# A change to a kernel

A Trainium2 kernel in raw Bass. Each change is traced through the code before it is run; then its result is given, and at the end why.

## The inputs

From the reference program:

~~~python
kernel_name = 'mk_pixart_resid_d2_seqx_r4_76b3ec'
~~~

The reference program's inputs, by name, type and shape:

~~~text
x: float32 [1, 2048, 256]
ctx_1024: float32 [1, 1601, 256]
condB_tau: float32 [1]
fside_BxS2_0: float32 [1, 1601]
condB_pt: float32 [1]
_lenS2: int32 [1]
L0_xcond_Wq: float32 [256, 256]
L0_xcond_bq: float32 [256]
L0_xcond_Wk: float32 [256, 256]
L0_xcond_bk: float32 [256]
L0_xcond_Wv: float32 [256, 256]
L0_xcond_bv: float32 [256]
L0_xcond_Wo: float32 [256, 256]
L0_xcond_bo: float32 [256]
L0_ffn_router_w: float32 [8, 256]
L0_ffn_router_b: float32 [8]
L0_ffn_expert_w: float32 [8, 256, 256]
L0_ffn_expert_b: float32 [8, 256]
L1_xcond_W_a: float32 [256, 256]
L1_xcond_W_c: float32 [256, 512]
L1_ffn_slot_init: float32 [64, 256]
L1_ffn_w1: float32 [512, 128]
L1_ffn_b1: float32 [128]
L1_ffn_w2: float32 [128, 64]
L1_ffn_b2: float32 [64]
L1_ffn_tau: float32 [1]
L1_ffn_Wih: float32 [768, 256]
L1_ffn_Whh: float32 [768, 256]
L1_ffn_bih: float32 [768]
L1_ffn_bhh: float32 [768]
L1_ffn_wq: float32 [256, 64]
L1_ffn_bq: float32 [64]
L1_ffn_wk: float32 [256, 64]
L1_ffn_bk: float32 [64]
L1_ffn_wv: float32 [256, 256]
L1_ffn_bv: float32 [256]
L1_ffn_ln_g: float32 [256]
L1_ffn_ln_b: float32 [256]
L1_ffn_wvp: float32 [256, 256]
L1_ffn_bvp: float32 [256]
L1_ffn_wo: float32 [256, 256]
L1_ffn_bo: float32 [256]
~~~

## The kernel

This version passes the check below. Parts that the changes do not touch are left out, as marked.

~~~python
# ... lines 1 to 3 stand in the diff
F32 = mybir.dt.float32
BF16 = mybir.dt.bfloat16
I32 = mybir.dt.int32
ALU = mybir.AluOpType
ACT = mybir.ActivationFunctionType
AX = mybir.AxisListType
P = 128
T, D = 2048, 256
S = 1601
H, E = 16, 16
KT = D // P
CT = 512
NC = T // CT
TT = CT // P
HG = 4
NG = H // HG
ST = (S + P - 1) // P
LAST = S - (ST - 1) * P
NX = 8
NE = 2 * TT * NX // 4
W = 256
NS, TOPK = 64, 8
DQ, DH = 64, 128
QUARTERS = 4
SPLIT = (S + QUARTERS - 1) // QUARTERS
QUARTER_START = [min(q * SPLIT, S - SPLIT) for q in range(QUARTERS)]
# ... lines 30 to 35 stand in the diff
DELTA_ROW = 96
MAX_ROW = 99
ROWS = 101
START = ([("L", 0), ("C", 0), ("K", 0), ("T", 0), ("Q", 0), ("D", 0)] + [("V", i) for i in range(2)] + [("K", 1)]
         + [("V", i) for i in range(2, 4)] + [("K", 2)] + [("V", i) for i in range(4, 6)] + [("K", 3)]
         + [("V", i) for i in range(6, ST)] + [("L", 1), ("M", 0), ("T", 1), ("L", 2), ("Q", 1), ("T", 2), ("W", 0),
# ... lines 42 to 53 stand in the diff
def units_of(k):
    per = NG * UNITS
# ... lines 56 to 61 stand in the diff
    with ExitStack() as ctx:
        def sb(name, shape, dt=F32):
            return ctx.enter_context(nc.sbuf_tensor(name, shape, dt))
        def ps(name, shape, dt=F32):
            return ctx.enter_context(nc.psum_tensor(name, shape, dt))
        def sem(name):
            return ctx.enter_context(nc.semaphore(name))
        q_parts = nc.dram_tensor("q_parts", (3, D, T + CT), BF16, kind="Internal").ap()
        k_parts = nc.dram_tensor("k_parts", (3, D, S), BF16, kind="Internal").ap()
        x3_dram = nc.dram_tensor("x3", (T, D), F32, kind="Internal").ap().rearrange("(a p) d -> p a d", p=P)
        x_dram = io["x"].rearrange("(a p) d -> p a d", p=P)
        xres = sb("xres", [P, TT, D])
        kst_raw = sb("k_stack", [P, H * S // 2 + 8])
        kst = kst_raw[:, 0:H * S // 2].bitcast(BF16).rearrange("p (h s) -> p h s", h=H)
        qst = sb("q_stack", [P, NG, HG, CT], BF16)
        v_sb = sb("v_heads", [P, ST, H, 32])
        probs_raw = sb("probs", [P, 2 * HG * CT])
        probs = probs_raw[:].rearrange("p (b h t) -> p b h t", b=2, h=HG)
        ctxT = probs_raw[:, 0:KT * S].rearrange("p (k s) -> p k s", k=KT)
        expert_w = sb("expert_w", [P, KT, NX * D])
# ... lines 82 to 84 left out
        att = attc_raw[:, 0:2 * CT].rearrange("p (t d) -> p t d", t=TT)
        attT = attc_raw[:, 2 * CT:4 * CT].rearrange("p (k n) -> p k n", k=KT)
        o_raw = sb("o_unnormed", [P, CT])
        scratch = sb("scratch", [P, CT])
        wo_rows = sb("wo_rows", [P, KT, D])
        alphaT_raw = sb("alphaT", [P, T])
        alphaT = alphaT_raw[0:NS + 1, :]
# ... lines 92 to 95 left out
        xb = sb("xb", [P, TT, D])
        xn = sb("xn", [P, TT, D + 1])
        xnT = sb("xnT", [P, KT, CT])
        work = sb("work", [P, TT, W])
        work2 = sb("work2", [P, TT, W])
        hT = sb("hT", [P, CT])
        q32 = work[:].rearrange("p t w -> p (t w)").rearrange("p (m n) -> p m n", m=2)
        rest = work2[:].rearrange("p t w -> p (t w)").rearrange("p (m n) -> p m n", m=2)
        ident = sb("ident", [P, P])
        z_inv = sb("z_inv", [P, TT, HG])
        iota_w = scratch[:, W:2 * W]
        keep = sb("keep", [P, W])
# ... lines 108 to 112 left out
        win_k = sb("win_k", [P, KT, W])
# ... lines 114 to 116 left out
        w1 = sb("w1", [P, 2 * KT, DH])
        w2 = sb("w2", [DH, NS])
        rw = sb("router_w", [P, KT, NX])
        rb = sb("router_b", [P, NX])
        rank = sb("rank", [P, NX])
        eb = sb("expert_b_tiles", [TT * NX, TT, D])
        bo0 = sb("bo0", [P, D])
        bv0 = scratch[:, 0:D]
        b2 = sb("b2", [P, NS])
        b1 = sb("b1", [P, 1])
        hbias = sb("hbias", [P, 1])
# ... lines 128 to 136 left out
        aT = work2[:].rearrange("p (k a) w -> p k (a w)", k=KT)
        ones_sb = xres[:].rearrange("p t d -> p (t d)")[0:H, :].bitcast(BF16)
        mx = sb("mx", [P, QUARTERS, HG * TT])
        mxc = sb("mxc", [P, HG * TT])
        mrow = sb("mrow", [HG * TT, 2, P], BF16)
# ... lines 142 to 147 left out
        lg8 = sb("lg8", [P, TT, NX])
        ex8 = sb("ex8", [P, TT, NX])
        hot8 = sb("hot8", [P, TT, NX])
        st4 = sb("st4", [P, 8, TT])
        gateT = sb("gateT", [TT * NX, P])
# ... lines 153 to 155 left out
        lg, lgr, elg, alpha = (work[:].rearrange("p t w -> p (t w)")[:, TT * NS * i:TT * NS * (i + 1)]
                               .rearrange("p (t n) -> p t n", t=TT) for i in range(4))
        top8 = sb("top8", [P, TT, TOPK])
        slot_acc = sb("slot_acc", [NS, D + 1])
        at = [0]
# ... lines 161 to 181 left out
        att_sT = late(NS, NS)
        svo = late(NS + 1, D)
# ... lines 184 to 200 stand in the diff
            p_nmax p_exp p_attn p_attT_ps p_attT p_comm p_var p_rstd p_y p_yT_ps p_yT p_sv p_svb p_svT_ps p_svT
            p_svo p_svo_sb out_psum out_ready out_stored""".split()
        s = {n: sem(n) for n in names}
        ctx_loaded = [sem(f"ctx_loaded{i}") for i in range(ST // 3)]
        w_loaded = [sem(f"w_loaded{i}") for i in range(3)]
        parts_stored = [[sem(f"parts_stored{b}_{m}") for m in range(KT)] for b in range(2)]
        q_loaded = [sem(f"q_loaded{g}") for g in range(NG)]
        m_loaded = [sem(f"m_loaded{g}") for g in range(NG)]
# ... lines 209 to 226 stand in the diff
            (wc[:], io["L1_W_cT"].rearrange("(k p) n -> p k n", p=P)),
            (w1[:], io["w1"].rearrange("(k p) n -> p k n", p=P)),
            (w2[:], io["w2"]),
# ... lines 230 to 254 left out
        def block_cols(kind, i):
            return k_cols[i][1] if kind == "K" else CT
        def wait_stored(eng, b, m):
            eng.wait_ge(parts_stored[b % 2][m], 16 * (b // 2 + 1))
# ... lines 259 to 265 stand in the diff
        def _(sp):
            def load_w(i, name):
# ... lines 268 to 273 left out
            sp.dma_start(xa[:], x_dram[:, 0:TT, :]).then_inc(x_start[0], 16)
# ... lines 275 to 289 left out
            def store(b, kind, i):
                at_col, n = k_cols[i] if kind == "K" else (CT * i, CT)
                dst = k_parts if kind == "K" else q_parts
# ... lines 293 to 305 left out
            for b, (kind, i) in enumerate(BLOCKS):
# ... lines 307 to 309 left out
                if BLOCKS[b] == LAST_K:
# ... lines 311 to 317 left out
                    sp.dma_start(q_parts[:, :, T:T + CT], q_parts[:, :, 0:CT]).then_inc(s["q0_copied"], 16)
            sp.wait_ge(s["fills_set"], 1)
            for dst, src in wo_loads + eb_loads:
                sp.dma_start(dst, src).then_inc(s["ld_fill"], 16)
            for b in (N_BLOCKS - 2, N_BLOCKS - 1):
                for m in range(KT):
                    wait_stored(sp, b, m)
            sp.wait_ge(s["q0_copied"], 16)
# ... lines 326 to 351 stand in the diff
                sp.dma_start(dst, src).then_inc(s["ld_slot"], 16)
            sp.wait_ge(s["x3_stored"], 16 * NC)
            sp.dma_start(x_end, x3_dram).then_inc(s["x_end_loaded"], 16)
# ... lines 355 to 358 left out
            for g in range(NG):
                sp.wait_ge(q_loaded[g], 96 * (NC + (g < 3)))
            sp.wait_ge(m_loaded[0], 32 * (NC + 1))
# ... lines 362 to 364 left out
        def _(pool):
# ... lines 366 to 394 left out
            def behind(c, k):
                if k == 4:
                    pool.wait_ge(s["x_loaded"], 16 * (c + 1))
                    pool.tensor_tensor(xres[:], xres[:], bo0[:].unsqueeze(1).broadcast_to((P, TT, D)), ALU.add)\
                        .then_inc(s["xres_ready"], 1)
                if k in LN_SLOTS:
                    rsqrt(NC + 3 * c + LN_SLOTS.index(k) + 1)
            def chunk(c, first):
                for k in range(SLOTS):
# ... lines 404 to 410 stand in the diff
            pool.wait_ge(s["p_var"], 1)
            pool.tensor_scalar(small[:, 9:10], small[:, 8:9], 1e-5, None, ALU.add)
# ... lines 413 to 415 left out
        def _(act):
            for dst, src in ((ident[:], io["c_ident"]), (bv0[:], io["L0_bv"].partition_broadcast(P))):
                act.dma_start(dst, src).then_inc(s["ld_early"], 16)
# ... lines 419 to 426 left out
            def block_hi(b, kind, i):
                n = block_cols(kind, i)
                bias, scale = (qk_bias[:, 1, :], 1.0) if kind == "K" else (qk_bias[:, 0, :], tau[:, 2:3])
                for m in range(KT):
# ... lines 431 to 436 left out
                    act.activation(part_bufs[b % 2][:, m, 0, 0:n], ps_e[m][:, 0:n], ACT.Identity,
                                   bias=bias[:, m:m + 1], scale=scale).then_inc(s["blk_hi"], 1)
            act.wait_ge(s["masks_ready"], 1)
            for kind, i in START:
# ... lines 441 to 455 left out
                if kind == "W":
                    act.wait_ge(s["win_psum"], 1)
                    act.copy(win_k[:], ps_x[:].rearrange("p (k w) -> p k w", k=KT))
                    act.copy(win_v[:], ps_o[:].rearrange("p (k w) -> p k w", k=KT)).then_inc(s["win_copied"], 1)
            def exps(c, k):
                n = rows_of(k % ST)
                need(act, s["pv_done"], SLOTS * c + k - 1)
                for h in range(HG):
                    act.wait_ge(s["qk_ready"], SLOTS * HG * c + HG * k + h + 1)
# ... lines 465 to 476 stand in the diff
                if k == 9:
                    take_xnT(("t1a", "t1b"), c)
                if k == 11:
                    act.wait_ge(s["lg8_ready"], c + 1)
# ... lines 481 to 487 stand in the diff
                    act.wait_ge(s["negmax_ready"], c + 1)
                    act.activation(tail[:], st4[:, 0, :], ACT.Exp, bias=neg_big[:, 0:1])
                    for t in range(TT):
                        last = act.activation(work2[:, t, :], work[:, t, :], ACT.Exp, bias=st4[:, 0, t:t + 1],
                                              accum_out=rowsum[:, t:t + 1])
                    last.then_inc(s["rowsum_ready"], 1)
# ... lines 494 to 510 stand in the diff
                        last = act.activation(elg[:, t, :], lg[:, t, :], ACT.Exp, bias=st4[:, 1, t:t + 1])
# ... lines 512 to 518 stand in the diff
                    if st == 1 and (g or not first):
                        take_o(c, g - 1)
                    exps(c, k)
# ... lines 522 to 528 stand in the diff
                behind(NC - 1, k)
# ... lines 530 to 532 left out
            act.activation(gate_n, gate_n, ACT.Tanh).then_inc(s["p_n"], 1)
# ... lines 534 to 537 left out
        def _(pe):
            def project(b, kind, i):
                at_col, n = k_cols[i] if kind == "K" else (0, CT)
                src, w = (ctxT, 0) if kind == "K" else (xnT, 2)
# ... lines 542 to 547 left out
                for m in range(KT):
                    if b:
                        pe.wait_ge(s["blk_hi"], KT * (b - 1) + m + 1)
                    for k in range(KT):
# ... lines 552 to 570 stand in the diff
                    project(BLOCKS.index((kind, i)), kind, i)
# ... lines 572 to 608 left out
            pe.wait_ge(s["ld_ones"], 16 * NG)
            pe.wait_ge(s["v_taken"], ST)
            for v in range(UNITS + LEAD):
# ... lines 612 to 666 stand in the diff
                    bank_free(pe, name, c)
# ... lines 668 to 676 stand in the diff
                    xnT_there(("t1a", "t1b"), c)
# ... lines 678 to 703 stand in the diff
                    xnT_there(("t2a", "t2b"), c)
                    for i in range(2):
                        name = f"score{i}"
                        bank_free(pe, name, c)
# ... lines 708 to 793 stand in the diff
                wait_taken(pe, name, NC - 1)
            def transpose_slots(src, ready, done):
# ... lines 796 to 836 left out
        def _(dve):
# ... lines 838 to 887 left out
            def stats(src):
# ... lines 889 to 892 left out
                for t in range(TT):
                    last = dve.bn_aggr(mv[:, t, :], bst[:, t, :])
                last.then_inc(s["var_ready"], 1)
            def normal(src, n):
                dve.wait_ge(s["rstd_ready"], n)
                for t in range(TT):
# ... lines 899 to 921 stand in the diff
                if kind == "L":
                    x_chunk = (xa, xb)[i % 2]
# ... lines 924 to 935 left out
                if kind == "M":
                    masks()
# ... lines 938 to 982 stand in the diff
                    top = st4[:, 2, :].unsqueeze(2).broadcast_to((P, TT, NX))
                    dve.tensor_tensor(hot8[:], lg8[:], top, ALU.is_equal)
                    dve.drain()
                    dve.tensor_tensor(lg8[:], lg8[:], top, ALU.subtract).then_inc(s["lg8_ready"], 1)
# ... lines 987 to 1001 left out
                if k == 20:
# ... lines 1003 to 1010 stand in the diff
                    stats(xb)
                if k == 29:
                    normal(xb, NC + 3 * c + 2)
                if k == 32:
# ... lines 1015 to 1022 stand in the diff
                    dve.tensor_reduce(st4[:, 6, :], work[:], AX.X, ALU.max)
# ... lines 1024 to 1026 left out
                if k == 33:
# ... lines 1028 to 1033 left out
                    for t in range(TT):
                        last = dve.scalar_tensor_tensor(out=work[:, t, :], in0=work2[:, t, :], scalar=st4[:, 6, t:t + 1],
                                                        in1=gauss[:], op0=ALU.mult, op1=ALU.mult)
                    last.then_inc(s["a_ready"], 1)
                if k == 37:
                    wait_taken(dve, "z0", c)
                    wait_taken(dve, "z1", c)
                    dve.tensor_tensor(xres[:], xb[:], work[:], ALU.add).then_inc(s["x3_ready"], 1)
                    stats(xres)
                if k == 38:
# ... lines 1044 to 1051 stand in the diff
                    for t in range(TT):
                        dve.max(top8[:, t, :], lg[:, t, :])
                    dve.drain()
                    dve.tensor_scalar(st4[:, 1, :], top8[:, :, 0], -1.0, None, ALU.mult).then_inc(s["lg_ready"], 1)
# ... lines 1056 to 1059 left out
                if k == 43:
# ... lines 1061 to 1067 left out
                    dve.drain()
                    dve.tensor_tensor(alpha, elg, st4[:, 5, :].unsqueeze(2).broadcast_to((P, TT, NS)), ALU.mult)\
# ... lines 1070 to 1076 stand in the diff
                    g, st = k // ST, k % ST
# ... lines 1078 to 1098 stand in the diff
            dve.wait_ge(s["ld_slot"], 16 * len(slot_loads))
            dve.tensor_scalar(small[:, 0:1], slot_acc[:, D:D + 1], 1e-8, None, ALU.add)
# ... lines 1101 to 1103 left out
            dve.tensor_scalar(vec, slot_acc[:, 0:D], small[:, 1:2], None, ALU.mult).then_inc(s["p_si"], 1)
# ... lines 1105 to 1162 left out
def kernel(**inputs):
# ... lines 1164 to 1189 left out
    io = {k: nc.dram_tensor(f"in_{k}", a.shape, _mybir.dt.from_np(a.dtype), kind="ExternalInput").ap() for k, a in arrays.items()}
    io["out"] = nc.dram_tensor("out_0", (T, D), _mybir.dt.float32, kind="ExternalOutput").ap()
# ... lines 1192 to 1194 left out
~~~

## The check

Each version is built for the chip and then run in the instruction-level simulator with its race detector on. The run must end, and the outputs must be finite and agree with the reference within bounds. A version can fail by a data race, a semaphore race, a deadlock, NaN or inf, wrong values, a read of memory that it has not written, or a refusal by the build. The simulator fills memory that was never written with NaN and refuses most reads of bytes that still belong to an earlier tile. The race detector takes semaphore waits and drains, with what follows from them, as order. Queue order serves between TensorE's matmuls and transposes, except in the row-tile case below; on another engine it does not order a compute instruction's write after an earlier compute instruction's read, whatever the distance. It also counts as data races, when nothing orders them, two engines on one PSUM bank and 32-partition quadrant, reads included; two matmuls from different row tiles of one tiling mode into one bank and quadrant; and two Pool instructions in which different Q7 cores both read or both write the same 16 partitions, the cores being counted from each operand's start partition. A wait on an engine's compute instruction covers its earlier compute instructions. Most reads of SBUF or PSUM bytes last written under another tensor's name are refused, padding included.

## Change 1, to the kernel above

~~~diff
--- before.py
+++ after.py
@@ -1,3 +1,4 @@
+import itertools
 from contextlib import ExitStack
 import concourse.bass as bass
 from concourse import mybir
@@ -30,6 +31,7 @@
 UNITS = TT * HG * QUARTERS
 SLOTS = NG * ST
 LEAD = 14
+RING = 3
 SHIFT = 1
 BIG = 1.0e9
 PART_GROUPS = ((0, 0, 3), (3, 1, 2), (5, 2, 1))
@@ -42,12 +44,10 @@
             ("L", 3), ("Q", 2), ("T", 3), ("Q", 3)])
 LAST_K = ("K", ST // 4)
 BLOCKS = [step for step in START if step[0] in "KQ"]
-JOBS = (["ota", "otb", "y0", "y1", "t1a", "t1b", "router"] + [f"e{i}" for i in range(4)] + ["gateT"] + [f"e{i}" for i in range(4, 8)]
-        + ["gb0", "gb1"] + [f"e{i}" for i in range(8, 16)]
-        + ["t2a", "t2b", "score0", "score1", "aTa", "aTb", "z0", "z1", "t3a", "t3b", "h", "logits", "slots", "alphaT"])
-JOB = {name: i for i, name in enumerate(JOBS)}
-USES = len(JOBS) // 2
-assert len(JOBS) % 2 == 0
+BEHIND = {3: ["ota", "otb"], 5: ["y0"], 6: ["y1"], 9: ["t1a", "t1b"], 10: ["router"],
+          **{11 + i: [f"e{i}"] for i in range(8)}, 15: ["gateT", "e4"], 19: ["gb0", "gb1"],
+          **{20 + i: [f"e{8 + i}"] for i in range(8)}, 30: ["t2a", "t2b"], 31: ["score0", "score1"], 34: ["aTa", "aTb"],
+          35: ["z0"], 36: ["z1"], 39: ["t3a", "t3b"], 40: ["h"], 41: ["logits"], 44: ["slots", "alphaT"]}
 def need(eng, sem, value):
     if not (isinstance(value, int) and value <= 0):
         eng.wait_ge(sem, value)
@@ -56,6 +56,21 @@
     return [divmod(UNITS + LEAD + v, UNITS) for v in range(per * k // SLOTS, per * (k + 1) // SLOTS)]
 def max_end(k):
     return next((j for j, u in units_of(k % SLOTS) if u == UNITS - 1), None)
+def job_numbers():
+    order = [("m", 0)]
+    for c in range(NC):
+        for k in range(SLOTS):
+            g, st = divmod(k, ST)
+            if c:
+                order += [(name, c - 1) for name in BEHIND.get(k - SHIFT, [])]
+            if st == 2 and (c or g):
+                order.append(("o", NG * c + g - 1))
+            if max_end(k - 1) is not None:
+                order.append(("m", NG * c + max_end(k - 1)))
+    order.append(("o", NG * NC - 1))
+    order += [(name, NC - 1) for k in range(SLOTS) for name in BEHIND.get(k, [])]
+    return {job: i for i, job in enumerate(order)}
+JOB = job_numbers()
 def rows_of(st):
     return LAST if st == ST - 1 else P
 def build(nc, io):
@@ -184,17 +199,17 @@
         small = late(NS, 16)
         x_end = probs_raw[:].rearrange("p (a d) -> p a d", d=D)
         ps_e = [ps(f"ps_e{i}", [P, CT]) for i in range(2)]
-        ps_m = ps("ps_m", [P, 4, CT])
+        ps_m = ps("ps_m", [P, RING + 2, CT])
         ps_o = ps("ps_o", [P, CT])
-        ps_x = ps("ps_x", [P, CT])
+        ps_x = ps_m[:, RING + 1, :]
         names = """ld_const ld_early ld_cond ld_encwin ld_expert ld_delta ld_delta_k ld_ones ld_fill ld_k ld_slot
             x_loaded x3_stored x_end_loaded
             fills_set consts_set v_ones_set q0_copied delta_hi delta_parts window_start masks_ready
             blk_psum blk_hi blk_parts v_psum v_taken
             var_ready rstd_ready xn_ready xnT_psum xnT_ready
             win_psum win_copied hb_psum hb_ready mean_ready
-            max_ready max_taken mx_ready mT_ready mrow_ready
-            qk_ready exp_done pv_done o_taken o_turned att_ready
+            max_ready max_taken mx_ready
+            qk_ready exp_done pv_done o_taken
             xres_ready lg8_ready ex8_ready gate_ready negmax_ready rowsum_ready a_ready x3_ready
             lg_ready elg_ready alpha_ready
             p_si p_siT_ps p_siT p_gi p_rz p_sig p_npre p_n p_snew p_snT_ps p_snT p_qkv p_qkT p_lg
@@ -209,18 +224,18 @@
         x_start = [sem(f"x_start{i}") for i in range(2)]
         bank_filled = [sem(f"bank_filled{b}") for b in range(2)]
         bank_taken = [sem(f"bank_taken{b}") for b in range(2)]
-        def bank(job):
-            return ps_m[:, 2 + JOB[job] % 2, :]
+        def bank(job, c):
+            return ps_m[:, RING + JOB[job, c] % 2, :]
         def bank_free(eng, job, c):
-            need(eng, bank_taken[JOB[job] % 2], USES * c + JOB[job] // 2)
-        def filled(mm, job):
-            mm.then_inc(bank_filled[JOB[job] % 2], 1)
+            need(eng, bank_taken[JOB[job, c] % 2], JOB[job, c] // 2)
+        def filled(mm, job, c):
+            mm.then_inc(bank_filled[JOB[job, c] % 2], 1)
         def wait_filled(eng, job, c):
-            eng.wait_ge(bank_filled[JOB[job] % 2], USES * c + JOB[job] // 2 + 1)
-        def taken(ins, job):
-            ins.then_inc(bank_taken[JOB[job] % 2], 1)
+            eng.wait_ge(bank_filled[JOB[job, c] % 2], JOB[job, c] // 2 + 1)
+        def taken(ins, job, c):
+            ins.then_inc(bank_taken[JOB[job, c] % 2], 1)
         def wait_taken(eng, job, c):
-            eng.wait_ge(bank_taken[JOB[job] % 2], USES * c + JOB[job] // 2 + 1)
+            eng.wait_ge(bank_taken[JOB[job, c] % 2], JOB[job, c] // 2 + 1)
         block = ctx.enter_context(nc.Block())
         const_loads = [
             (iota_w[:], io["c_iota"].partition_broadcast(P)), (rank[:], io["c_rank"].partition_broadcast(P)),
@@ -259,7 +274,7 @@
         def load_q(eng, g, chunk):
             for j, part, n in PART_GROUPS:
                 for i in range(n):
-                    src = q_parts[part, HG * E * g:HG * E * (g + 1), bass.ds(chunk * CT, CT)]
+                    src = q_parts[part, HG * E * g:HG * E * (g + 1), chunk * CT:chunk * CT + CT]
                     eng.dma_start(qst[16 * (j + i):16 * (j + i) + 16, g, :, :], src.rearrange("(h e) t -> e h t", h=HG))\
                        .then_inc(q_loaded[g], 16)
         @block.sync
@@ -326,26 +341,26 @@
             sp.wait_ge(s["blk_psum"], KT * N_BLOCKS)
             for k in range(KT):
                 sp.dma_start(expert_w[:, k, :], io["expert_wT"][k]).then_inc(s["ld_expert"], 16)
-            sp.wait_ge(s["mrow_ready"], 1)
+            wait_taken(sp, "m", 0)
             def load_m(g):
                 for a in range(2):
                     sp.dma_start(qst[MAX_ROW + a:MAX_ROW + a + 1, g, :, :], mrow[:, a, :]).then_inc(m_loaded[g], 16)
             def store_x3(c):
                 sp.wait_ge(s["x3_ready"], c + 1)
-                sp.dma_start(x3_dram[:, bass.ds(c * TT, TT), :], xres[:]).then_inc(s["x3_stored"], 16)
+                sp.dma_start(x3_dram[:, c * TT:c * TT + TT, :], xres[:]).then_inc(s["x3_stored"], 16)
             def chunk_loads(c, behind):
                 for g in range(NG):
-                    sp.wait_ge(s["mrow_ready"], NG * c + g + 2)
+                    wait_taken(sp, "m", NG * c + g + 1)
                     load_m((g + 1) % NG)
                     load_q(sp, (g + 3) % NG, c if g == 0 else c + 1)
                     if g == NG - 1:
                         if behind:
                             store_x3(c - 1)
                             sp.wait_ge(s["x3_stored"], 16 * c)
-                        sp.dma_start(xres[:], x_dram[:, bass.ds(c * TT, TT), :]).then_inc(s["x_loaded"], 16)
+                        sp.dma_start(xres[:], x_dram[:, c * TT:c * TT + TT, :]).then_inc(s["x_loaded"], 16)
             load_m(0)
             chunk_loads(0, False)
-            with sp.Fori(1, NC) as c:
+            for c in range(1, NC):
                 chunk_loads(c, True)
             store_x3(NC - 1)
             for dst, src in slot_loads:
@@ -404,7 +419,7 @@
                     if not first:
                         behind(c - 1, k - SHIFT)
             chunk(0, True)
-            with pool.Fori(1, NC) as c:
+            for c in range(1, NC):
                 chunk(c, False)
             for k in range(SLOTS):
                 behind(NC - 1, k)
@@ -465,12 +480,13 @@
                     act.activation(probs[0:n, k % 2, h, :], ps_e[h % 2][0:n, :], ACT.Exp).then_inc(s["exp_done"], 1)
             def take_o(c, g):
                 act.wait_ge(s["pv_done"], SLOTS * c + ST * (g + 1))
-                need(act, s["att_ready"], NG * c + g)
+                if NG * c + g:
+                    wait_filled(act, "o", NG * c + g - 1)
                 act.copy(o_raw[:], ps_o[:]).then_inc(s["o_taken"], 1)
             def take_xnT(names, c, dst=xnT):
                 for k, name in enumerate(names):
                     wait_filled(act, name, c)
-                    taken(act.copy(dst[:, k, :], bank(name)), name)
+                    taken(act.copy(dst[:, k, :], bank(name, c)), name, c)
             def behind(c, k):
                 if k == 3:
                     take_xnT(("ota", "otb"), c, attT)
@@ -481,7 +497,7 @@
                     act.activation(ex8[:], lg8[:], ACT.Exp).then_inc(s["ex8_ready"], 1)
                 if k == 15:
                     wait_filled(act, "gateT", c)
-                    taken(act.copy(gateT[:], bank("gateT")[0:TT * NX, 0:P]), "gateT")
+                    taken(act.copy(gateT[:], bank("gateT", c)[0:TT * NX, 0:P]), "gateT", c)
                 if k == 30:
                     take_xnT(("t2a", "t2b"), c)
                 if k == 32:
@@ -494,17 +510,17 @@
                 if k == 34:
                     for kk, name in enumerate(("aTa", "aTb")):
                         wait_filled(act, name, c)
-                        taken(act.copy(aT[:, kk, :], bank(name)), name)
+                        taken(act.copy(aT[:, kk, :], bank(name, c)), name, c)
                 if k in (35, 36):
                     name = f"z{k - 35}"
                     wait_filled(act, name, c)
                     taken(act.activation(work[:, 2 * (k - 35):2 * (k - 35) + 2, :].rearrange("p a w -> p (a w)"),
-                                         bank(name), ACT.Tanh), name)
+                                         bank(name, c), ACT.Tanh), name, c)
                 if k == 39:
                     take_xnT(("t3a", "t3b"), c)
                 if k == 40:
                     wait_filled(act, "h", c)
-                    taken(act.activation(hT[:], bank("h"), ACT.Gelu, bias=hbias[:, 0:1]), "h")
+                    taken(act.activation(hT[:], bank("h", c), ACT.Gelu, bias=hbias[:, 0:1]), "h", c)
                 if k == 42:
                     act.wait_ge(s["lg_ready"], c + 1)
                     for t in range(TT):
@@ -512,7 +528,7 @@
                     last.then_inc(s["elg_ready"], 1)
                 if k == 44:
                     wait_filled(act, "alphaT", c)
-                    taken(act.copy(alphaT[0:NS, bass.ds(c * CT, CT)], bank("alphaT")[0:NS, :]), "alphaT")
+                    taken(act.copy(alphaT[0:NS, c * CT:c * CT + CT], bank("alphaT", c)[0:NS, :]), "alphaT", c)
             def chunk(c, first):
                 for k in range(SLOTS):
                     g, st = k // ST, k % ST
@@ -522,7 +538,7 @@
                     if not first:
                         behind(c - 1, k - SHIFT)
             chunk(0, True)
-            with act.Fori(1, NC) as c:
+            for c in range(1, NC):
                 chunk(c, False)
             take_o(NC, -1)
             for k in range(SLOTS):
@@ -552,19 +568,19 @@
                         mm = pe.matmul(ps_e[m][:, 0:n], wqkv[:, w, k, P * m:P * m + P], src[:, k, at_col:at_col + n],
                                        start=(k == 0), stop=(k == KT - 1))
                     mm.then_inc(s["blk_psum"], 1)
-            def max_unit(u, c, j, banks=2):
+            def max_unit(u, c, j):
                 g, n1 = j % NG, NG * c + j
                 t, h, q = u // (QUARTERS * HG), (u // QUARTERS) % HG, u % QUARTERS
                 if u == 0:
                     pe.wait_ge(q_loaded[j % NG], 96 * (c + j // NG + 1))
-                need(pe, s["max_taken"], UNITS * n1 + u + 1 - banks)
-                pe.matmul(ps_m[:, u % 2 if banks == 2 else (UNITS * n1 + u) % banks, 0:SPLIT], qst[0:MAX_ROW, g, h, P * t:P * t + P],
+                need(pe, s["max_taken"], UNITS * n1 + u + 1 - RING)
+                pe.matmul(ps_m[:, (UNITS * n1 + u) % RING, 0:SPLIT], qst[0:MAX_ROW, g, h, P * t:P * t + P],
                           kst[0:MAX_ROW, HG * g + h, QUARTER_START[q]:QUARTER_START[q] + SPLIT],
                           start=True, stop=True).then_inc(s["max_ready"], 1)
             def max_rows(n1):
-                need(pe, s["att_ready"], n1 - 1)
                 pe.wait_ge(s["mx_ready"], n1 + 1)
-                pe.transpose(ps_x[0:HG * TT, 0:P], mxc[:], ident[:]).then_inc(s["mT_ready"], 1)
+                bank_free(pe, "m", n1)
+                filled(pe.transpose(bank("m", n1)[0:HG * TT, 0:P], mxc[:], ident[:]), "m", n1)
             pe.wait_ge(s["ld_early"], 32)
             for kind, i in START:
                 if kind in "KQ":
@@ -612,55 +628,56 @@
                 if v == UNITS + 3:
                     pe.wait_ge(s["win_copied"], 1)
                     max_rows(0)
-                max_unit(v % UNITS, 0, v // UNITS, banks=4)
+                max_unit(v % UNITS, 0, v // UNITS)
             pe.wait_ge(s["blk_hi"], KT * N_BLOCKS)
             pe.wait_ge(s["ld_fill"], N_FILL)
             pe.wait_ge(s["ld_expert"], 32)
-            def pv(c, k, half):
-                cols = slice(CT // 2 * half, CT // 2 * (half + 1))
+            def pv(c, k):
                 g, st = k // ST % NG, k % ST
                 n = rows_of(st)
-                if half == 0:
-                    if st == 0:
-                        need(pe, s["o_taken"], NG * c + g)
-                    pe.wait_ge(s["exp_done"], HG * (SLOTS * c + k + 1))
+                if st == 0:
+                    need(pe, s["o_taken"], NG * c + g)
+                pe.wait_ge(s["exp_done"], HG * (SLOTS * c + k + 1))
                 for h in range(HG):
-                    mm = pe.matmul(ps_o[32 * h:32 * h + 32, cols], v_sb[0:n, st, HG * g + h, :],
-                                   probs[0:n, k % 2, h, cols], start=(st == 0 and half == 0),
-                                   stop=(st == ST - 1 and half == 1))
-                if half == 1:
-                    mm.then_inc(s["pv_done"], 1)
-            def turn_o(c, g):
-                pe.wait_ge(s["o_taken"], NG * c + g + 1)
-                pe.wait_ge(s["mrow_ready"], NG * c + g + 2)
+                    mm = pe.matmul(ps_o[32 * h:32 * h + 32, :], v_sb[0:n, st, HG * g + h, :], probs[0:n, k % 2, h, :],
+                                   start=(st == 0), stop=(st == ST - 1))
+                mm.then_inc(s["pv_done"], 1)
+            def turn_o(n):
+                pe.wait_ge(s["o_taken"], n + 1)
+                bank_free(pe, "o", n)
                 for t in range(TT):
-                    mm = pe.transpose(ps_x[:, P * t:P * t + P], o_raw[:, P * t:P * t + P], ident[:])
-                mm.then_inc(s["o_turned"], 1)
+                    mm = pe.transpose(bank("o", n)[:, P * t:P * t + P], o_raw[:, P * t:P * t + P], ident[:])
+                filled(mm, "o", n)
             def to_xnT(names, n, c):
                 pe.wait_ge(s["xn_ready"], n)
                 for k, name in enumerate(names):
                     bank_free(pe, name, c)
                     for t in range(TT):
-                        mm = pe.transpose(bank(name)[:, P * t:P * t + P], xn[:, t, P * k:P * k + P], ident[:])
-                    filled(mm, name)
+                        mm = pe.transpose(bank(name, c)[:, P * t:P * t + P], xn[:, t, P * k:P * k + P], ident[:])
+                    filled(mm, name, c)
             def xnT_there(names, c):
                 for name in names:
                     wait_taken(pe, name, c)
-            def experts(i, c):
+            def experts(i, c, units):
                 name, t, j = f"e{i}", i // 4, i % 4
                 bank_free(pe, name, c)
                 for k in range(KT):
-                    mm = pe.matmul(bank(name), xnT[:, k, P * t:P * t + P], expert_w[:, k, CT * j:CT * j + CT],
+                    if k:
+                        next_unit(units)
+                    mm = pe.matmul(bank(name, c), xnT[:, k, P * t:P * t + P], expert_w[:, k, CT * j:CT * j + CT],
                                    start=(k == 0), stop=(k == KT - 1))
-                filled(mm, name)
-            def behind(c, k):
+                filled(mm, name, c)
+            def next_unit(units):
+                for c, j, u in itertools.islice(units, 1):
+                    max_unit(u, c, j)
+            def behind(c, k, units=()):
                 if k == 3:
-                    pe.wait_ge(s["att_ready"], NG * (c + 1))
+                    wait_taken(pe, "o", NG * (c + 1) - 1)
                     for kk, name in enumerate(("ota", "otb")):
                         bank_free(pe, name, c)
                         for t in range(TT):
-                            mm = pe.transpose(bank(name)[:, P * t:P * t + P], att[:, t, P * kk:P * kk + P], ident[:])
-                        filled(mm, name)
+                            mm = pe.transpose(bank(name, c)[:, P * t:P * t + P], att[:, t, P * kk:P * kk + P], ident[:])
+                        filled(mm, name, c)
                 if k in (5, 6):
                     xnT_there(("ota", "otb"), c)
                     name = f"y{k - 5}"
@@ -668,9 +685,9 @@
                     for t in range(2):
                         tok = P * (2 * (k - 5) + t)
                         for kk in range(KT):
-                            mm = pe.matmul(bank(name)[:, D * t:D * t + D], attT[:, kk, tok:tok + P], wo_rows[:, kk, :],
+                            mm = pe.matmul(bank(name, c)[:, D * t:D * t + D], attT[:, kk, tok:tok + P], wo_rows[:, kk, :],
                                            start=(kk == 0), stop=(kk == KT - 1))
-                    filled(mm, name)
+                    filled(mm, name, c)
                 if k == 9:
                     to_xnT(("t1a", "t1b"), NC + 3 * c + 1, c)
                 if k == 10:
@@ -678,26 +695,26 @@
                     bank_free(pe, "router", c)
                     for t in range(TT):
                         for kk in range(KT):
-                            mm = pe.matmul(bank("router")[:, NX * t:NX * t + NX], xnT[:, kk, P * t:P * t + P],
+                            mm = pe.matmul(bank("router", c)[:, NX * t:NX * t + NX], xnT[:, kk, P * t:P * t + P],
                                            rw[:, kk, :], start=(kk == 0), stop=(kk == KT - 1))
-                    filled(mm, "router")
+                    filled(mm, "router", c)
                 if k == 15:
                     pe.wait_ge(s["gate_ready"], c + 1)
                     bank_free(pe, "gateT", c)
-                    filled(pe.transpose(bank("gateT")[0:TT * NX, 0:P], hot8[:].rearrange("p t e -> p (t e)"), ident[:]),
-                           "gateT")
+                    filled(pe.transpose(bank("gateT", c)[0:TT * NX, 0:P], hot8[:].rearrange("p t e -> p (t e)"), ident[:]),
+                           "gateT", c)
                 if 11 <= k < 19:
-                    experts(k - 11, c)
+                    experts(k - 11, c, units)
                 if k == 19:
                     wait_taken(pe, "gateT", c)
                     for i in range(2):
                         bank_free(pe, f"gb{i}", c)
                         for t in range(2):
-                            mm = pe.matmul(bank(f"gb{i}")[:, D * t:D * t + D], gateT[:], eb[:, 2 * i + t, :],
+                            mm = pe.matmul(bank(f"gb{i}", c)[:, D * t:D * t + D], gateT[:], eb[:, 2 * i + t, :],
                                            start=True, stop=True)
-                        filled(mm, f"gb{i}")
+                        filled(mm, f"gb{i}", c)
                 if 20 <= k < 28:
-                    experts(k - 12, c)
+                    experts(k - 12, c, units)
                 if k == 30:
                     to_xnT(("t2a", "t2b"), NC + 3 * c + 2, c)
                 if k == 31:
@@ -708,86 +725,84 @@
                         for t in range(2):
                             for kk in range(KT):
                                 tok = P * (2 * i + t)
-                                mm = pe.matmul(bank(name)[:, W * t:W * t + W], xnT[:, kk, tok:tok + P], win_k[:, kk, :],
+                                mm = pe.matmul(bank(name, c)[:, W * t:W * t + W], xnT[:, kk, tok:tok + P], win_k[:, kk, :],
                                                start=(kk == 0), stop=(kk == KT - 1))
-                        filled(mm, name)
+                        filled(mm, name, c)
                 if k == 34:
                     pe.wait_ge(s["a_ready"], c + 1)
                     for kk, name in enumerate(("aTa", "aTb")):
                         bank_free(pe, name, c)
                         for t in range(TT):
-                            mm = pe.transpose(bank(name)[:, P * t:P * t + P], work[:, t, P * kk:P * kk + P], ident[:])
-                        filled(mm, name)
+                            mm = pe.transpose(bank(name, c)[:, P * t:P * t + P], work[:, t, P * kk:P * kk + P], ident[:])
+                        filled(mm, name, c)
                 if k in (35, 36):
                     xnT_there(("aTa", "aTb"), c)
                     name = f"z{k - 35}"
                     bank_free(pe, name, c)
                     for t in range(2):
                         tok = P * (2 * (k - 35) + t)
-                        o = bank(name)[:, D * t:D * t + D]
+                        o = bank(name, c)[:, D * t:D * t + D]
                         for kk in range(KT):
                             pe.matmul(o, aT[:, kk, tok:tok + P], win_v[:, kk, :], start=(kk == 0), stop=False)
                         for kk in range(KT):
                             mm = pe.matmul(o, xnT[:, kk, tok:tok + P], wc[:, KT + kk, :], start=False, stop=(kk == KT - 1))
-                    filled(mm, name)
+                    filled(mm, name, c)
                 if k == 39:
                     to_xnT(("t3a", "t3b"), NC + 3 * c + 3, c)
                 if k == 40:
                     xnT_there(("t3a", "t3b"), c)
                     bank_free(pe, "h", c)
                     for kk in range(KT):
-                        mm = pe.matmul(bank("h"), w1[:, kk, :], xnT[:, kk, :], start=(kk == 0), stop=(kk == KT - 1))
-                    filled(mm, "h")
+                        mm = pe.matmul(bank("h", c), w1[:, kk, :], xnT[:, kk, :], start=(kk == 0), stop=(kk == KT - 1))
+                    filled(mm, "h", c)
                 if k == 41:
                     wait_taken(pe, "h", c)
                     bank_free(pe, "logits", c)
                     for t in range(TT):
-                        mm = pe.matmul(bank("logits")[:, NS * t:NS * t + NS], hT[:, P * t:P * t + P], w2[:],
+                        mm = pe.matmul(bank("logits", c)[:, NS * t:NS * t + NS], hT[:, P * t:P * t + P], w2[:],
                                        start=True, stop=True)
-                    filled(mm, "logits")
+                    filled(mm, "logits", c)
                 if k == 44:
                     pe.wait_ge(s["alpha_ready"], c + 1)
                     bank_free(pe, "slots", c)
                     bank_free(pe, "alphaT", c)
                     for t in range(TT):
-                        mm = pe.matmul(bank("slots")[0:NS, 0:D + 1], alpha[:, t, :], xn[:, t, :],
+                        mm = pe.matmul(bank("slots", c)[0:NS, 0:D + 1], alpha[:, t, :], xn[:, t, :],
                                        start=(t == 0), stop=(t == TT - 1))
-                    filled(mm, "slots")
+                    filled(mm, "slots", c)
                     for t in range(TT):
-                        mm = pe.transpose(bank("alphaT")[0:NS, P * t:P * t + P], alpha[:, t, :], ident[:])
-                    filled(mm, "alphaT")
+                        mm = pe.transpose(bank("alphaT", c)[0:NS, P * t:P * t + P], alpha[:, t, :], ident[:])
+                    filled(mm, "alphaT", c)
             def chunk(c, first):
                 for k in range(SLOTS):
                     g, st = k // ST, k % ST
                     n = rows_of(st)
                     if st == 0:
                         pe.wait_ge(m_loaded[g], 32 * (c + 1))
-                    units = units_of(k)
+                    units = iter([(c, j, u) for j, u in units_of(k)])
+                    spare = len(units_of(k)) - HG
                     for h in range(HG):
                         if h == 2:
                             if not first:
-                                behind(c - 1, k - SHIFT)
-                            if k or not first:
-                                pv(c, k - 1, 0)
+                                behind(c - 1, k - SHIFT, units)
+                            if first or not 0 <= k - SHIFT - 11 < 17:
+                                for _ in range(spare):
+                                    next_unit(units)
                         need(pe, s["exp_done"], HG * SLOTS * c + HG * k + h - 1)
                         pe.matmul(ps_e[h % 2][0:n, :], kst[0:ROWS, HG * g + h, P * st:P * st + n],
                                   qst[0:ROWS, g, h, :], start=True, stop=True).then_inc(s["qk_ready"], 1)
-                        for j, u in units[h:h + 1]:
-                            max_unit(u, c, j)
+                        next_unit(units)
                     if k or not first:
-                        pv(c, k - 1, 1)
-                    for j, u in units[HG:]:
-                        max_unit(u, c, j)
+                        pv(c, k - 1)
                     if st == 2 and (g or not first):
-                        turn_o(c, g - 1)
+                        turn_o(NG * c + g - 1)
                     if max_end(k - 1) is not None:
                         max_rows(NG * c + max_end(k - 1))
             chunk(0, True)
-            with pe.Fori(1, NC) as c:
+            for c in range(1, NC):
                 chunk(c, False)
-            for half in range(2):
-                pv(NC, -1, half)
-            turn_o(NC, -1)
+            pv(NC, -1)
+            turn_o(NG * NC - 1)
             for k in range(SLOTS):
                 behind(NC - 1, k)
             for name in ("slots", "alphaT"):
@@ -899,23 +914,22 @@
                     last = dve.tensor_scalar(xn[:, t, 0:D], src[:, t, :], mv[:, t, 0:1], rstd[:, t:t + 1],
                                              ALU.subtract, ALU.mult)
                 last.then_inc(s["xn_ready"], 1)
-            def take_max(u, n1, banks=2):
+            def take_max(u, n1):
                 t, h, q = u // (QUARTERS * HG), (u // QUARTERS) % HG, u % QUARTERS
                 dve.wait_ge(s["max_ready"], UNITS * n1 + u + 1)
                 col = TT * h + t
-                bank_of = u % 2 if banks == 2 else (UNITS * n1 + u) % banks
-                dve.tensor_reduce(mx[:, q, col:col + 1], ps_m[:, bank_of, 0:SPLIT], AX.X, ALU.max)\
+                dve.tensor_reduce(mx[:, q, col:col + 1], ps_m[:, (UNITS * n1 + u) % RING, 0:SPLIT], AX.X, ALU.max)\
                    .then_inc(s["max_taken"], 1)
             def max_columns():
                 dve.drain()
                 dve.tensor_reduce(mxc[:], mx[:].rearrange("p q c -> p c q"), AX.X, ALU.max).then_inc(s["mx_ready"], 1)
                 dve.drain()
             def max_out(n1):
-                dve.wait_ge(s["mT_ready"], n1 + 1)
-                dve.tensor_scalar(mrow[:, 0, :], ps_x[0:HG * TT, 0:P], -1.0, None, ALU.mult)
+                wait_filled(dve, "m", n1)
+                dve.tensor_scalar(mrow[:, 0, :], bank("m", n1)[0:HG * TT, 0:P], -1.0, None, ALU.mult)
                 dve.drain()
-                dve.scalar_tensor_tensor(out=mrow[:, 1, :], in0=ps_x[0:HG * TT, 0:P], scalar=-1.0, in1=mrow[:, 0, :],
-                                         op0=ALU.mult, op1=ALU.subtract).then_inc(s["mrow_ready"], 1)
+                taken(dve.scalar_tensor_tensor(out=mrow[:, 1, :], in0=bank("m", n1)[0:HG * TT, 0:P], scalar=-1.0,
+                                               in1=mrow[:, 0, :], op0=ALU.mult, op1=ALU.subtract), "m", n1)
             for kind, i in START:
                 if kind in "KQ":
                     split(BLOCKS.index((kind, i)), kind, i)
@@ -938,45 +952,44 @@
                     dve.wait_ge(s["hb_psum"], 1)
                     dve.tensor_tensor(hbias[:], ps_x[:, 0:1], b1[:], ALU.add).then_inc(s["hb_ready"], 1)
             for v in range(UNITS + LEAD):
-                take_max(v % UNITS, v // UNITS, banks=4)
+                take_max(v % UNITS, v // UNITS)
                 if v == UNITS - 1:
                     max_columns()
                 if v == UNITS + 4:
                     max_out(0)
-            def normalise(c, g):
-                dve.wait_ge(s["o_turned"], NG * c + g + 1)
-                turned = ps_x[:].rearrange("p (t j e) -> p t j e", t=TT, j=HG)
+            def normalise(n):
+                wait_filled(dve, "o", n)
+                turned = bank("o", n).rearrange("p (t j e) -> p t j e", t=TT, j=HG)
                 dve.reciprocal(z_inv[:], turned[:, :, :, E])
                 dve.drain()
-                at = HG * E * (g % NG)
-                dve.tensor_tensor(att[:, :, at:at + HG * E].rearrange("p t (j e) -> p t j e", j=HG), turned[:, :, :, 0:E],
-                                  z_inv[:].unsqueeze(3).broadcast_to((P, TT, HG, E)), ALU.mult)\
-                   .then_inc(s["att_ready"], 1)
+                at = HG * E * (n % NG)
+                taken(dve.tensor_tensor(att[:, :, at:at + HG * E].rearrange("p t (j e) -> p t j e", j=HG), turned[:, :, :, 0:E],
+                                        z_inv[:].unsqueeze(3).broadcast_to((P, TT, HG, E)), ALU.mult), "o", n)
             def take_experts(i, c):
                 t, j = i // 4, i % 4
                 for e in (2 * j, 2 * j + 1):
                     dve.drain()
                     if e % 2 == 0:
                         wait_filled(dve, f"e{i}", c)
-                    last = dve.scalar_tensor_tensor(out=xb[:, t, :], in0=bank(f"e{i}")[:, D * (e % 2):D * (e % 2) + D],
+                    last = dve.scalar_tensor_tensor(out=xb[:, t, :], in0=bank(f"e{i}", c)[:, D * (e % 2):D * (e % 2) + D],
                                                     scalar=hot8[:, t, e:e + 1], in1=(xb if e else xa)[:, t, :],
                                                     op0=ALU.mult, op1=ALU.add)
-                taken(last, f"e{i}")
+                taken(last, f"e{i}", c)
             def behind(c, k):
                 if k in (6, 7):
                     i = k - 6
                     dve.wait_ge(s["xres_ready"], c + 1)
                     wait_filled(dve, f"y{i}", c)
                     taken(dve.tensor_tensor(xa[:, 2 * i:2 * i + 2, :], xres[:, 2 * i:2 * i + 2, :],
-                                            bank(f"y{i}").rearrange("p (a d) -> p a d", a=2), ALU.add), f"y{i}")
+                                            bank(f"y{i}", c).rearrange("p (a d) -> p a d", a=2), ALU.add), f"y{i}", c)
                 if k == 7:
                     stats(xa)
                 if k == 8:
                     normal(xa, NC + 3 * c + 1)
                 if k == 11:
                     wait_filled(dve, "router", c)
-                    taken(dve.tensor_tensor(lg8[:], bank("router")[:, 0:TT * NX].rearrange("p (t e) -> p t e", t=TT),
-                                            rb[:].unsqueeze(1).broadcast_to((P, TT, NX)), ALU.add), "router")
+                    taken(dve.tensor_tensor(lg8[:], bank("router", c)[:, 0:TT * NX].rearrange("p (t e) -> p t e", t=TT),
+                                            rb[:].unsqueeze(1).broadcast_to((P, TT, NX)), ALU.add), "router", c)
                     dve.drain()
                     dve.tensor_reduce(st4[:, 2, :], lg8[:], AX.X, ALU.max)
                     dve.drain()
@@ -1003,8 +1016,8 @@
                     for i, dst in enumerate((xb[:, 0:2, :], xa[:, 2:4, :])):
                         dve.drain()
                         wait_filled(dve, f"gb{i}", c)
-                        taken(dve.tensor_tensor(dst, dst, bank(f"gb{i}").rearrange("p (a d) -> p a d", a=2), ALU.add),
-                              f"gb{i}")
+                        taken(dve.tensor_tensor(dst, dst, bank(f"gb{i}", c).rearrange("p (a d) -> p a d", a=2), ALU.add),
+                              f"gb{i}", c)
                 if 21 <= k < 29:
                     take_experts(k - 13, c)
                 if k == 28:
@@ -1015,8 +1028,8 @@
                     for i in range(2):
                         wait_filled(dve, f"score{i}", c)
                         taken(dve.tensor_tensor(work[:, 2 * i:2 * i + 2, :],
-                                                bank(f"score{i}").rearrange("p (a w) -> p a w", a=2),
-                                                keep[:].unsqueeze(1).broadcast_to((P, 2, W)), ALU.mult), f"score{i}")
+                                                bank(f"score{i}", c).rearrange("p (a w) -> p a w", a=2),
+                                                keep[:].unsqueeze(1).broadcast_to((P, 2, W)), ALU.mult), f"score{i}", c)
                     dve.drain()
                     dve.tensor_tensor(work[:], work[:], neg_mask[:].unsqueeze(1).broadcast_to((P, TT, W)), ALU.add)
                     dve.drain()
@@ -1044,8 +1057,8 @@
                     normal(xres, NC + 3 * c + 3)
                 if k == 42:
                     wait_filled(dve, "logits", c)
-                    taken(dve.tensor_tensor(lg, bank("logits")[:, 0:TT * NS].rearrange("p (t n) -> p t n", t=TT),
-                                            b2[:].unsqueeze(1).broadcast_to((P, TT, NS)), ALU.add), "logits")
+                    taken(dve.tensor_tensor(lg, bank("logits", c)[:, 0:TT * NS].rearrange("p (t n) -> p t n", t=TT),
+                                            b2[:].unsqueeze(1).broadcast_to((P, TT, NS)), ALU.add), "logits", c)
                     dve.drain()
                     dve.tensor_scalar(lg, lg, rtau[:, 1:2], None, ALU.mult)
                     dve.drain()
@@ -1070,7 +1083,7 @@
                        .then_inc(s["alpha_ready"], 1)
                 if k == 45:
                     wait_filled(dve, "slots", c)
-                    taken(dve.tensor_tensor(slot_acc[:], slot_acc[:], bank("slots")[0:NS, 0:D + 1], ALU.add), "slots")
+                    taken(dve.tensor_tensor(slot_acc[:], slot_acc[:], bank("slots", c)[0:NS, 0:D + 1], ALU.add), "slots", c)
                     dve.drain()
             def chunk(c, first):
                 for k in range(SLOTS):
@@ -1078,21 +1091,21 @@
                     if st == 3 and (g or not first):
                         if g == 1 and not first:
                             wait_filled(dve, "y1", c - 1)
-                        normalise(c, g - 1)
-                    if not first:
-                        behind(c - 1, k - SHIFT)
-                    for j, u in units_of(k):
+                        normalise(NG * c + g - 1)
+                    for i, (j, u) in enumerate(units_of(k)):
                         take_max(u, NG * c + j)
+                        if u == UNITS - 1:
+                            max_columns()
+                        if i == 0 and not first:
+                            behind(c - 1, k - SHIFT)
                     if max_end(k - 1) is not None:
                         j = max_end(k - 1)
                         need(dve, m_loaded[(j - 1) % NG], 32 * (c + (j - 1) // NG + 1))
                         max_out(NG * c + j)
-                    if max_end(k) is not None:
-                        max_columns()
             chunk(0, True)
-            with dve.Fori(1, NC) as c:
+            for c in range(1, NC):
                 chunk(c, False)
-            normalise(NC, -1)
+            normalise(NG * NC - 1)
             for k in range(SLOTS):
                 behind(NC - 1, k)
             dve.memset(alphaT_raw[NS:NS + 1, :], 1.0)
~~~

### Trace

1. The diff in order.
   - Header: imports `itertools`, adds `RING = 3`, and replaces `JOBS`/`USES` with `BEHIND` and a global numbering `JOB[name, c]`.
   - PSUM: `ps_m` goes from 4 to `RING + 2` banks, and `ps_x` becomes a view of `ps_m` bank 4. Semaphores `mT_ready`, `mrow_ready`, `o_turned` and `att_ready` go.
   - Bank helpers: jobs alternate between `ps_m` banks 3 and 4, with global counts in `bank_filled` and `bank_taken`.
   - SP, Pool, ACT, PE and DVE: `Fori` loops become Python loops, so offsets are static. The removed semaphores' waits become waits on jobs "m" and "o".
   - PE: max units rotate over 3 banks. `pv` is no longer halved. Units come from an iterator and are partly consumed inside `experts`.
   - DVE: `take_max` uses the ring, `behind` runs after the first take of a slot, and `max_columns` follows unit 63.

2. PSUM space. Before: 2 + 4 + 1 + 1 = 8 banks. After: 2 + 5 + 1 = 8. The Trainium skill's PSUM page gives 8 banks of 2 KiB, so it fits. Each `CT` row of 512 fp32 is exactly one bank.

3. Is the job numbering the order in which PE emits? With per = 4·64 = 256 and 52 slots, slot k has units 256k//52 to 256(k+1)//52 − 1. Unit 63 falls at v = 49, 113, 177, 241, which are slots 10, 23, 36, 49, so `max_rows` comes at k = 11, 24, 37, 50. `turn_o` comes at k = 2, 15, 28, 41. PE runs `behind`, `pv`, `turn_o`, `max_rows`, and `job_numbers` appends in that same order. At step 15, "gateT" precedes "e4" in both. The numbering agrees.

4. Does old use of `ps_x` in the start phase collide with a job? Job 0, ("m", 0), takes bank 3, which the former four-bank start loop already used at that point. Bank 4 is first a job bank at job 1, in chunk 0. By then PE has passed `win_copied` and `mx_ready`, and DVE's `hbias` read precedes the latter. Uses of `ps_x` in lines left out cannot be judged.

5. Removed waits. `att_ready` guarded `o_raw` against the transposes. Now `wait_filled(act, "o", NG * c + g - 1)` means that the transposes have finished reading `o_raw`. SP's `mrow_ready` is replaced by `wait_taken(sp, "m", ...)`, signalled by the second `mrow` write. Both close.

6. Does the PE iterator hand out every unit of every slot? Calls per slot: four `next_unit(units)` after the QK matmuls, one inside each `experts` call (`if k:` with KT = 2), and `spare = len - HG` more under `if first or not 0 <= k - SHIFT - 11 < 17`. The old tail `for j, u in units[HG:]` is gone.
   - Chunk 0: `first` is true, so 4 + spare calls cover everything.
   - k = 12, c = 1: units 59 to 63, five. `behind(0, 11)` calls `experts(0, ...)`, so 1 + 4 = 5. Covered.
   - k = 28: step 27 calls `experts(15, ...)`. Covered.
   - k = 40: the condition is true, so spare runs.
   - k = 20: 20 − 1 − 11 = 8 lies in 0..16, so spare is not run. Step 19 is the "gb0"/"gb1" step: `11 <= k < 19` is false for 19 and so is `20 <= k < 28`. Only four calls happen. The slot has 5120//52 = 98 up to 5376//52 = 103, hence units 98 to 102, five of them.

   Unit v = 102 (j = 2, u = 52) is never issued by PE at k = 20 in chunks 1, 2 and 3.

7. DVE still takes it: `for i, (j, u) in enumerate(units_of(k))` calls `take_max` for all five. In chunk 1 its number is n = 64·6 + 52 = 436, and it waits `max_ready >= 437`. PE has issued numbers 0 to 435, so the count is 436. At slot 21 PE issues 437, which needs `max_taken >= 435`; DVE has 436, so it goes and the count becomes 437. DVE then reads bank 436 % 3 = 1, holding the result of unit 433. From here DVE trails PE by one: taking n needs PE to have issued n + 1.

8. Is that lag a hang already in chunk 1? At slot 21, DVE's first take, number 437, needs count 438, meaning unit 104 was issued. PE issues 103 at h = 0 and 104 at h = 1, before `behind` at h = 2. DVE then reaches `behind(0, 20)` and takes "gb0". Chunk 1 gets through with a misplaced maximum. Is it a data race? PE's next write into a bank needs `max_taken` past the older number, so take and write stay ordered.

9. Chunk 2 drops its own unit 102, number 64·10 + 52 = 692. At slot 21 PE issues 693 (h = 0, needs `max_taken >= 691`) and 694 (h = 1, needs 692).
   - Can DVE supply 692? With one unit missing, 691 needs count 692. After PE issues 691 the count is 691, so DVE has taken numbers up to 690 and `max_taken` is 691. PE issues 693, the count becomes 692, DVE takes 691 and `max_taken` is 692. PE issues 694, and the count becomes 693. DVE takes 692, finishing slot 20.
   - DVE's slot 21 begins with number 693, which needs count 694.
   - PE at h = 2 enters `behind(1, 20)`, `experts(8, ...)`, whose first wait is `bank_free(pe, name, c)` for "e8". The jobs run gb0, gb1, e8 with no "o" or "m" between slots 20 and 21, so e8 shares a bank with gb0 and waits until gb0 is taken.
   - DVE takes gb0 in its `if k == 20` branch, which `if i == 0 and not first: behind(c - 1, k - SHIFT)` runs only after that first `take_max` of slot 21.

   DVE waits for a third unit from PE, and PE's next unit lies behind `bank_free`. Neither moves.

10. Could another engine raise `max_ready` or the needed `bank_taken`? `max_ready` is incremented only by `max_unit`. The gb0 increment comes only from the DVE line `taken(dve.tensor_tensor(dst, dst, bank(f"gb{i}", c)...` . No escape exists, whatever the timing.

11. Weighing. The lost unit in slot 20 is certain on every schedule. It spoils maxima in chunk 1 first, but outputs are not compared until the run ends, and a stale maximum only shifts a softmax. The circular wait in chunk 2, slot 21, stops the run before the comparison. The forecast is a hang, with PE on "e8" and DVE on `max_ready`.

Verdict before the run: it deadlocks (chance of passing: 3 in 100).

### Result

The version deadlocked.

~~~text
DeadlockException: Deadlock detected!
simulate(): machine quiescent with 44 timeline(s) still parked — deadlock:
  core 0 I-10785: parked on SemWait { wait: SyncWait { sync_type: semaphore, id: 137, ant_name: Some("max_ready"), wait_mode: sem_ge_imm, wait_value: Some(694), wait_reg: None }, receive_overhead_ns: 7 }
  core 0 I-1799: parked on SemWait { wait: SyncWait { sync_type: semaphore, id: 140, ant_name: Some("qk_ready"), wait_mode: sem_ge_imm, wait_value: Some(503), wait_reg: None }, receive_overhead_ns: 8 }
  core 0 I-272: parked on SemWait { wait: SyncWait { sync_type: semaphore, id: 213, ant_name: Some("bank_taken1"), wait_mode: sem_ge_imm, wait_value: Some(41), wait_reg: None }, receive_overhead_ns: 0 }
  core 0 I-445: parked on SemWait { wait: SyncWait { sync_type: semaphore, id: 127, ant_name: Some("var_ready"), wait_mode: sem_ge_imm, wait_value: Some(9), wait_reg: None }, receive_overhead_ns: 35 }
  core 0 I-6232: parked on SemWait { wait: SyncWait { sync_type: semaphore, id: 213, ant_name: Some("bank_taken1"), wait_mode: sem_ge_imm, wait_value: Some(38), wait_reg: None }, receive_overhead_ns: 29 }
[cut]
~~~

## Trying a fix

Steps 6 and 9 found it. DVE is parked on `max_ready` 694 for number 693. PE is parked on `bank_taken1` 38: "e8" is job 77, behind gb0, job 75. The repair must issue the spare unit at step 19. The message is cut.

~~~diff
--- before.py
+++ after.py
@@ -786,5 +786,5 @@
                             if not first:
                                 behind(c - 1, k - SHIFT, units)
-                            if first or not 0 <= k - SHIFT - 11 < 17:
+                            if first or k - SHIFT == 19 or not 0 <= k - SHIFT - 11 < 17:
                                 for _ in range(spare):
                                     next_unit(units)
~~~

Slot 20 now makes one spare call plus four, which covers units 98 to 102. Every other slot from 12 to 28 calls `experts` once, so PE's issue order and DVE's takes agree again. The spare unit needs only takes from the slot before, so no new cycle appears. The remaining risk is a race or bank hazard in chunks 2 and 3 that the hang hid; the two-bank job chain looks closed in the printed lines. Chance of passing: 88 in 100.

The patched version passed the check.

The run confirms that one spare call at step 19 closes the hang and that no hidden race or wrong value shows in the later chunks; the patched version was not run on a chip. The patch cures the fault, adds no wait but the one on `max_taken` that the issued unit carries, and gives up no part of the change. A `next_unit(units)` in PE's `if k == 19:` branch would be another place to mend.

## Why change 1 failed

The deciding rule comes from the code: DVE takes every unit in `units_of(k)`, so PE must issue every one. Before the change the tail loop `for j, u in units[HG:]` issued whatever was left of a slot, whichever step `behind` ran.

A chip would likely hang too: the circular wait follows from the code's counts, and the Trainium skill has VectorE strictly in order and matmuls in program order. Chip: not run.

The trace in hindsight. The forecast before the first run was right. Step 6 decided it by counting calls in slot 20, and step 9 carried the loss to the circular wait; both hold. The result bears out step 8, since chunk 1 gets through. Step 4 said that uses of `ps_x` in left-out lines could not be judged; the verdict did not rest on it, and the patched version passes with that view unchanged. The misplaced maximum of steps 7 and 8 has the same cause, so the patched version lacks it. Its effect on the outputs was never compared, because the run stopped first.

To carry over. When a loop that issues all remaining work is replaced by a fixed number of iterator calls under a range condition, count the calls against the items at each step, above all at a step inside the range that takes another branch. Then compare the producer's total with the consumer's waits.
